# A change to a kernel

A Trainium2 kernel in raw Bass. Each change is traced through the code before it is run; then its result is given, and at the end why.

## The inputs

From the reference program:

~~~python
kernel_name = 'mk_seq_preln_d2_jaxref_r8_526a00'
~~~

The reference program's inputs, by name, type and shape:

~~~text
L0_attn_x: float32 [8, 256, 256]
L0_attn_weight_qkv: float32 [3072, 256]
L0_attn_weight_proj: float32 [256, 2048]
L0_ffn_weight: float32 [256, 256]
L0_ffn_bias: float32 [256]
L0_ffn_ln_gamma: float32 [256]
L0_ffn_ln_beta: float32 [256]
L1_attn_W_in: float32 [768, 256]
L1_attn_b_in: float32 [768]
L1_attn_W_out: float32 [256, 256]
L1_attn_b_out: float32 [256]
L1_ffn_wq_gate: int32 [704, 256]
L1_ffn_s_gate: float32 [704]
L1_ffn_wq_up: int32 [704, 256]
L1_ffn_s_up: float32 [704]
L1_ffn_wq_down: int32 [256, 704]
L1_ffn_s_down: float32 [256]
~~~

## The kernel

This version passes the check below. Parts that the changes do not touch are left out, as marked.

~~~python
from contextlib import ExitStack
import numpy as np
import concourse.bass as bass
from concourse import mybir
F32 = mybir.dt.float32
F32R = mybir.dt.float32r
I32 = mybir.dt.int32
ALU = mybir.AluOpType
ACT = mybir.ActivationFunctionType
AX = mybir.AxisListType
P = 128
NB = 8
S = 256
D = 256
KT = D // P
ST = S // P
NH = 16
NG = 4
DH = 128
J = NH // 2
HEADS_PER_GROUP = NH // NG
H = 64
SCALE = float(1.0 / np.sqrt(np.float32(DH)))
EPS = 1e-5
MASKED = -3.0e38
HID = 704
ZERO_POINT = 128.0
HT = -(-HID // P)
HLAST = HID - (HT - 1) * P
CH = 1024
NRAW = 7
PASSES = ((0, 0), (0, 1), (1, 0))
def build(nc, x_in, wk_in, wv_in, wq_in, wp_in, wt_in, gb_in, bias_in, bin_in, win_in, wout_in, wgu_in, sgu_in,
          wd_in, rope_in, out):
    with ExitStack() as ctx:
        def sb(name, shape, dt=F32):
            return ctx.enter_context(nc.sbuf_tensor(name, shape, dt))
        def sem(name):
            return ctx.enter_context(nc.semaphore(name))
        x = sb("x", [P, NB * ST, D])
        xn = sb("xn", [P, ST, D])
        xT = sb("xT", [P, 2, KT, S], F32R)
        big = sb("big", [P, 12 * CH], F32R)
        wk = big[:, 0:2 * CH].rearrange("p (a k n) -> p a k n", a=2, k=KT)
        wv = big[:, 2 * CH:4 * CH].rearrange("p (a k n) -> p a k n", a=2, k=KT)
        wq = big[:, 4 * CH:12 * CH].rearrange("p (c a k n) -> p c a k n", c=4, a=2, k=KT)
        wp = sb("wp", [P, 4, 2, 4, D], F32R)
        raw = sb("raw", [P, NRAW, CH])
        kT = sb("kT", [P, 2, NG, S], F32R)
        v = sb("v", [P, 2, ST, NG * DH], F32R)
        qT = sb("qT", [P, 2, 2, S], F32R)
        prob = sb("prob", [P, 2, 2, 3 * P])
# ... lines 53 to 59 stand in the diff
        stats = sb("stats", [P, ST, 6])
        moments = sb("moments", [P, ST, 2])
        rstd = sb("rstd", [P, ST])
        exponent = sb("exponent", [P, 4])
        ident = sb("ident", [P, P])
        lin_w = big[:, 0:6 * 512].rearrange("p (a k n) -> p a k n", a=2, k=KT)
        def gu_parts(ap):
            whole = 4 * (HID - HLAST)
            return (ap[:, 0:whole].rearrange("p (g k n) -> p g k n", g=2, k=KT),
                    ap[:, whole:4 * HID].rearrange("p (k g n) -> p k g n", k=KT, g=2))
# ... lines 70 to 109 left out
        scaled = (y, qkv[:, 0, 0, 0:2 * D].rearrange("p (t d) -> p t d", t=ST))
        q_bias = sb("q_bias", [P, 2])
        A_sb = sb("A_sb", [P, 2])
        l_moments = sb("linear_moments", [P, ST, 2])
# ... lines 114 to 120 left out
        biases = sb("biases", [P, 3, D])
# ... lines 122 to 141 left out
        bank = [ctx.enter_context(nc.psum_tensor(f"bank{i}", [P, 512], F32)) for i in range(8)]
        bM, bQ, bS0, bS1, bT0, bT1, bO, bY = bank
# ... lines 144 to 147 left out
        s_wsplit = sem("early_weights_split")
        s_whi = sem("early_weights_hi")
        s_wpool = sem("late_weights_split")
# ... lines 151 to 156 left out
        s_xTp = sem("xT_in_psum")
        s_xhi = sem("xT_hi")
        s_xlo = sem("xT_lo")
        s_kp = sem("k_in_psum")
# ... lines 161 to 163 left out
        s_vhi = sem("v_hi")
        s_vlo = sem("v_lo")
        s_qp = sem("q_in_psum")
        s_qhi = sem("q_hi")
        s_qlo = sem("q_lo")
# ... lines 169 to 175 stand in the diff
        s_pn1 = sem("probs_ready_head1")
        s_pTp = sem("pT_in_psum")
        s_pThi = sem("pT_hi")
# ... lines 179 to 261 left out
        s_gd = sem("down_in_psum")
        s_gsc = sem("down_scaled")
        s_ga = sem("gated_added")
        s_gl = sem("gated_last_pair_added")
# ... lines 266 to 270 left out
        s_out = sem("out_stored")
        x_v = x_in.rearrange("b (t p) d -> b p t d", p=P)
        out_v = out.rearrange("b (t p) d -> b p t d", p=P)
        EARLY = ["k", ("q", 0)]
        LATE = ["v", ("q", 1), ("p", 0), ("q", 2), ("p", 1), ("q", 3), ("p", 2), ("p", 3)]
# ... lines 276 to 285 left out
        def piece(src, room, first, last, rows=P):
# ... lines 287 to 291 left out
        LAYER_WEIGHTS = [
# ... lines 293 to 298 left out
        IN0, IN1, GU0, GU1, OUT, DOWN0, DOWN1 = range(7)
        LANDED = {IN0: (0, 16), IN1: (0, 16), OUT: (1, 48), GU0: (2, 64), GU1: (2, 64), DOWN0: (3, 48), DOWN1: (3, 48)}
        INTS = (GU0, GU1, DOWN0, DOWN1)
# ... lines 302 to 307 left out
        def wait_apart(eng, semaphore, value):
            eng.wait_ge(semaphore, value)
            if not isinstance(value, int):
                eng.sem_inc(s_carrier, 1)
        def ahead(n, j, steps):
            return (n, j + steps) if j + steps < J else (n + 1, j + steps - J)
        def ternary_bank(n):
            return bO if isinstance(n, int) and n == NB - 1 else bM
        def z_of(n):
            return z_parts[isinstance(n, int) and n == NB - 1]
        def f32(ap):
# ... lines 319 to 321 left out
        def _(sp):
            sp.dma_start(x[:, 0:ST, :], x_v[0]).then_inc(s_x[0], 16)
            for n, c in enumerate(CHUNKS):
                if n >= NRAW:
                    old = CHUNKS[n - NRAW]
                    sp.wait_ge(*((s_wsplit, EARLY.index(old) + 1) if old in EARLY else (s_wpool, LATE.index(old) + 1)))
                sp.dma_start(raw[:, n % NRAW, :], chunk_parts(c)[0]).then_inc(s_raw[n], 16)
                if n == 3:
                    sp.dma_start(x[:, ST:2 * ST, :], x_v[1]).then_inc(s_x[1], 16)
            sp.dma_start(raw_t, wt_in).then_inc(s_rawt, 16)
            for b in range(2, NB):
                sp.dma_start(x[:, ST * b:ST * (b + 1), :], x_v[b]).then_inc(s_x[b], 16)
            for dst, src in ((biases, bias_in), (b_in, bin_in), (gamma_beta, gb_in), (s_gu, sgu_in), (rope, rope_in)):
                sp.dma_start(dst[:], src).then_inc(s_tab, 16)
            sp.dma_start(s_shifted[HLAST:2 * HLAST], sgu_in[0:HLAST]).then_inc(s_tab, 16)
            sp.wait_ge(s_wsplit, len(EARLY))
            sp.wait_ge(s_wpool, len(LATE))
            sp.dma_start(raw_in, win_in).then_inc(s_rawl[0], 16)
            for e in range(2):
                rows = wout_in[:, 0:D].rearrange("(i e) n -> e i n", e=2)[e]
                sp.dma_start(raw_out[e * H:(e + 1) * H, 0:D], rows).then_inc(s_rawl[1], 16)
            sp.dma_start(raw_out[:, D:2 * D], wout_in[:, D:2 * D]).then_inc(s_rawl[1], 16)
            gu_cols, gu_first, gu_last = gu_parts(raw_gu.bitcast(I32)), wgu_in.rearrange("p (g k n) -> p g k n", g=2, k=KT), HID - HLAST
            for g in range(2):
                sp.dma_start(gu_cols[0][:, g], gu_first[:, g, :, 0:gu_last]).then_inc(s_rawl[2], 16)
                sp.dma_start(gu_cols[1][:, :, g], gu_first[:, g, :, gu_last:HID]).then_inc(s_rawl[2], 16)
            wd = raw_d.bitcast(I32).rearrange("p (i n) -> p i n", i=HT)
# ... lines 349 to 358 stand in the diff
            pool.memset(mask[:], 0.0).then_inc(s_const, 1)
            pool.memset(exponent[:, :], -0.5)
# ... lines 361 to 365 left out
            pool.affine_select(out=ident[:], in_=ident[:], compare_op=ALU.not_equal, fill=1.0, base=0,
                               pattern=[[-1, P]], channel_multiplier=1).then_inc(s_const, 1)
            pool.affine_select(out=mask[:, P:2 * P], in_=mask[:, P:2 * P], compare_op=ALU.is_ge, fill=MASKED,
                               base=0, pattern=[[-1, P]], channel_multiplier=1).then_inc(s_const, 1)
            def inv_std(call):
                wait_apart(pool, s_mo, call + 1)
                pool.tensor_scalar(variance[:, :], moments[:, :, 1], EPS, None, ALU.add).then_inc(s_var, 1)
# ... lines 373 to 377 left out
            def add_row(n, row):
                xs = x[:, bass.ds(ST * n, ST), :]
# ... lines 380 to 383 left out
            def k_rotate(n):
# ... lines 385 to 393 left out
                pool.tensor_tensor(k, k_cos[q], k_sin[q], ALU.add).then_inc(s_lr, 1)
            def q_rotate(n):
# ... lines 396 to 398 left out
                pool.tensor_tensor(q_sb[n % 2][:, 0, :].rearrange("p (t s) -> p t s", t=ST), q_cos, q_sin, ALU.add).then_inc(s_lqr, 1)
            def linear_scale(n):
                wait_apart(pool, s_lmo, n + 1)
                pool.tensor_scalar(l_variance[:, :], l_moments[:, :, 1], EPS, None, ALU.add).then_inc(s_lva, 1)
                pool.tensor_tensor(l_new[:, 0], l_moments[:, :, 0], minus_one[:, :], ALU.mult).then_inc(s_lva, 1)
                wait_apart(pool, s_lva, 2 * n + 2)
                pool.tensor_tensor(l_new[:, 1], l_variance[:, :], exponent[:, 0:ST], ALU.pow).then_inc(s_lrd, 1)
                wait_apart(pool, s_lrd, n + 1)
                at = bass.ds(ST * n, ST)
                pool.tensor_tensor(l_neg_mean[:, at], l_new[:, 0], ones[:, 0:ST], ALU.mult)
                pool.tensor_tensor(l_rstd[:, at], l_new[:, 1], ones[:, 0:ST], ALU.mult)
                pool.tensor_tensor(l_scale[:, 0, at], l_new[:, 1], ones[:, 0:ST], ALU.add)
                pool.tensor_tensor(l_scale[:, 1, at], l_new[:, 0], l_new[:, 1], ALU.mult).then_inc(s_lrs, 1)
# ... lines 412 to 421 left out
            def normalise(n, j):
                wait_apart(pool, s_ri, J * n + j + 1)
                for r, (a, b) in enumerate(((0, P), (P, 3 * P))):
                    m = pool.tensor_scalar(prob[:, j % 2, 0, a:b], prob[:, j % 2, 0, a:b], rowinv[:, j % 2, r:r + 1], None, ALU.mult)
                m.then_inc(s_pn0, 1)
            def late_lo(i):
                n = CHUNKS.index(LATE[i])
                hi, lo = chunk_parts(LATE[i])[1]
                pool.wait_ge(s_raw[n], 16)
                pool.wait_ge(s_wph, i + 1)
                pool.tensor_tensor(lo, raw[:, n % NRAW, :], f32(hi), ALU.subtract).then_inc(s_wpool, 1)
            def gated_weights_lo(n, part):
                src, (high, low), _ = LAYER_WEIGHTS[n]
                at = slice(part * HID // 2, (part + 1) * HID // 2)
                pool.wait_ge(s_qp, J * NB - 2)
                pool.wait_ge(s_lwhi, n + 1)
                pool.tensor_tensor(low[:, at], src[:, at], f32(high[:, at]), ALU.subtract).then_inc(s_gwlo, 1)
# ... lines 439 to 481 left out
            def linear(n):
# ... lines 483 to 491 left out
                if n == 4:
                    linear_scale(NB - 1)
# ... lines 494 to 504 stand in the diff
            for n in range(NB):
                linear(n)
            def finish(b, q):
                xs = x[:, bass.ds(ST * b, ST), :]
                wait_apart(pool, s_gsc, b + 1)
                pool.tensor_tensor(xs, xs, scaled[q][:, :, :], ALU.add).then_inc(s_ga, 1)
            pool.sem_inc(s_ga, 2)
            def gated(m, first, last):
# ... lines 513 to 525 left out
        def mm3(pe, out, lhs, rhs, first, last, passes=PASSES):
            for i, (a, b) in enumerate(passes):
                m = pe.matmul(out, lhs(a), rhs(b), start=first and i == 0, stop=last and i == len(passes) - 1,
                              skip_group_check=True)
            return m
        @block.tensor
        def _(pe):
            def transposes(out, src):
                for k in range(KT):
                    for t in range(ST):
                        m = pe.transpose(out[:, k * S + t * P:k * S + (t + 1) * P], src[:, t, k * P:(k + 1) * P], ident[:])
                return m
            def x_transpose(n):
                pe.wait_ge(s_xn, n + 1)
# ... lines 540 to 545 stand in the diff
                else:
                    pe.wait_ge(s_klo, 2 * n + 1)
                for i in range(2):
                    g = 2 * half + i
                    for k in range(KT):
                        m = mm3(pe, bM[:, i * S:(i + 1) * S], lambda a: wk[:, a, k, g * DH:(g + 1) * DH],
                                lambda a: xT[:, a, k, :], k == 0, k == KT - 1)
                m.then_inc(s_kp, 1)
            def v_project(n, t):
# ... lines 555 to 557 left out
                    pe.wait_ge(s_vlo, 2 * n + 1)
                for k in range(KT):
                    m = mm3(pe, bM[:, :], lambda a: xT[:, a, k, t * P:(t + 1) * P], lambda a: wv[:, a, k, :],
# ... lines 561 to 568 stand in the diff
                        m = mm3(pe, bQ[:, i * S:(i + 1) * S],
                                lambda a: wq[:, h // 4, a, k, (h % 4) * DH:(h % 4 + 1) * DH],
                                lambda a: xT[:, a, k, :], k == 0, k == KT - 1)
                m.then_inc(s_qp, 1)
            def scores(n, j):
                t, g = J * n + j, 2 * j // HEADS_PER_GROUP
                pe.wait_ge(s_qlo, t + 1)
                pe.wait_ge(s_klo, 2 * n + 1 + g // 2)
                first = isinstance(n, int) and n == 0 and j == 0
                if not first:
                    pe.wait_ge(s_mx, 2 * t)
# ... lines 580 to 599 left out
            def attend(n, j):
# ... lines 601 to 608 left out
                late = bO[:, :].rearrange("p (h s) -> p h s", h=2)[:, :, P:2 * P]
# ... lines 610 to 612 left out
            def out_project(n, j):
                pe.wait_ge(s_olo, J * n + j + 1)
                if j == 0 and not (isinstance(n, int) and n == 0):
                    pe.wait_ge(s_ya, n)
                for i in range(2):
                    h = 2 * j + i
                    for t in range(ST):
                        m = mm3(pe, bY[:, t * D:(t + 1) * D],
                                lambda a: oT[:, j % 2, a, i * S + t * P:i * S + (t + 1) * P],
# ... lines 622 to 633 stand in the diff
                    first = isinstance(n, int) and n == 0 and j == 0
                    if first:
                        v_project(n, 1)
                    if j < J - 2 or not last:
                        scores(*ahead(n, j, 2))
                    if j == 0 and not first:
                        v_project(n, 1)
                    if isinstance(n, int) and n == 0:
                        if j == 2:
                            pe.wait_ge(s_vlo, 2)
                            pe.wait_ge(s_abs, 1)
                            pe.matmul(bM[:, 0:1], ones[:, :], abs_sum[:, 0:1], start=True, stop=True).then_inc(s_absp, 1)
# ... lines 646 to 695 left out
            def linear_transpose(n):
# ... lines 697 to 701 left out
                transposes(bM, xn).then_inc(s_lT, 1)
            bKV = ((bS0, bS1), (bT0, bT1))
            def linear_kv(n, t):
                out = bKV[n % 2][t]
                pe.wait_ge(s_llo, n + 1)
                if n == 0:
                    pe.wait_ge(s_blo, 1)
                    pe.wait_ge(s_inlo, 2)
                    pe.wait_ge(s_mx, 2 * J * NB)
                elif n == 1:
                    pe.wait_ge(s_pTlo, 2 * J * NB)
                else:
                    pe.wait_ge(s_lkv, n - 1)
                for k in range(KT):
                    mm3(pe, out[:, :], lambda a: xTs[n % 2][:, a, k, t * P:(t + 1) * P], lambda a: lin_w[:, a, k, D:3 * D],
                        k == 0, False)
                pe.matmul(out[:, :], mean_rows, kv_bias, start=False, stop=True, skip_group_check=True).then_inc(s_kvp, 1)
            def linear_q(n):
                if n == 0:
                    pe.wait_ge(s_llo, 1)
                    pe.wait_ge(s_inlo, 2)
                    pe.wait_ge(s_qlo, J * NB)
# ... lines 724 to 759 left out
            def linear(n):
# ... lines 761 to 771 left out
                if n == NB - 1:
                    pe.wait_ge(s_los, 4)
                    pe.wait_ge(s_lAc, n)
                    pe.matmul(bO[:, 8:12], ones[:, :], lo_sums[:, :], start=True, stop=True).then_inc(s_lop, 1)
# ... lines 776 to 779 left out
            bG, bU, bD = (bS0, bT0), (bS1, bT1), (bQ, bO)
            def gated_transpose(b):
# ... lines 782 to 786 left out
                transposes(bM, xn).then_inc(s_gT, 1)
# ... lines 788 to 809 left out
            def down_project(m, i, weight_parts, half=None):
# ... lines 811 to 823 left out
                for b in range(2) if half is None else (half,):
                    if i == 0 and not (isinstance(m, int) and m == 0):
                        pe.wait_ge(s_gsc, 2 * m - 1 + b)
# ... lines 827 to 835 left out
                    if i == HT - 1:
                        mm.then_inc(s_gd, 1)
            def gated(m, first, last, weight_parts):
                for i in range(HT):
                    if not (first and i < 2):
# ... lines 841 to 843 left out
                    elif not first:
                        down_project(m - 1, HT - 2 + i, weight_parts)
                    if i in (2, 4) and not last:
                        gated_transpose(2 * m + 1 + i // 2)
            def keep_busy(count):
                for _ in range(count):
                    pe.transpose(bY[:, 0:P], ident[:], ident[:])
            pe.wait_ge(s_const, 4)
# ... lines 852 to 861 stand in the diff
            weights(0, late=1)
            v_project(0, 0)
            scores(0, 1)
            weights(0, late=2)
            q_project(0, 2)
# ... lines 867 to 891 left out
        def _(act):
            def hi(out, src, waits, done):
                act.wait_ge(*waits)
                act.activation(out, src, ACT.Copy).then_inc(done, 1)
            def early(i):
                n = CHUNKS.index(EARLY[i])
                act.wait_ge(s_raw[n], 16)
                act.activation(chunk_parts(EARLY[i])[1][0], raw[:, n % NRAW, :], ACT.Copy).then_inc(s_whi, 1)
            def late_hi(i):
                n = CHUNKS.index(LATE[i])
                act.wait_ge(s_raw[n], 16)
                act.activation(chunk_parts(LATE[i])[1][0], raw[:, n % NRAW, :], ACT.Copy).then_inc(s_wph, 1)
            def x_hi(n):
                hi(xT[:, 0].rearrange("p k s -> p (k s)"), bM[:, :], (s_xTp, n + 1), s_xhi)
            def k_hi(n, half):
                hi(kT[:, 0, 2 * half:2 * half + 2].rearrange("p g s -> p (g s)"), bM[:, :], (s_kp, 2 * n + half + 1), s_khi)
            def v_hi(n, t):
                hi(v[:, 0, t], bM[:, :], (s_vp, 2 * n + t + 1), s_vhi)
            def q_hi(n, j):
                hi(qT[:, 0].rearrange("p h s -> p (h s)"), bQ[:, :], (s_qp, J * n + j + 1), s_qhi)
            def pT_hi(n, j):
                t = J * n + j
                hi(pT0[:, 0], bT0[:, :], (s_pTp, 2 * t + 1), s_pThi)
                hi(pT1[:, 0], bT1[:, 0:2 * P], (s_pTp, 2 * t + 2), s_pThi)
            def o_hi(n, j):
# ... lines 917 to 932 stand in the diff
                            subtract_zero_point(GU0, 1)
                        if j == 1:
# ... lines 935 to 938 left out
                        if j == 3:
                            subtract_zero_point(GU1, 0)
                        if j == 4:
                            gated_weights_hi(GU1, 0)
                    if isinstance(n, int) and n == 0 and j + 4 < len(LATE):
                        late_hi(j + 4)
# ... lines 945 to 955 stand in the diff
                    if j == 4:
                        linear_x_hi(0, 0) if last else x_hi(n + 1)
                    if isinstance(n, int) and n == 0:
# ... lines 959 to 990 left out
            def late_layer_hi(n):
                src, (high, _), _ = LAYER_WEIGHTS[n]
                act.wait_ge(s_rawl[LANDED[n][0]], LANDED[n][1])
                if n in (DOWN0, DOWN1):
                    act.activation(high, src.bitcast(I32), ACT.Copy, bias=-ZERO_POINT).then_inc(s_lwhi, 1)
# ... lines 996 to 999 left out
                else:
                    act.activation(high, src, ACT.Copy).then_inc(s_lwhi, 1)
            def gated_weights_hi(n, half):
                src, (high, _), _ = LAYER_WEIGHTS[n]
                at = slice(half * HID, (half + 1) * HID)
                act.wait_ge(s_qp, J * (NB - 1) + 2)
# ... lines 1006 to 1009 left out
            def sum_lo(col, src, low):
                act.activation(src, f32(low), ACT.Abs, accum_out=lo_sums[:, col:col + 1]).then_inc(s_los, 1)
# ... lines 1012 to 1019 left out
            def subtract_zero_point(n, half):
                src = LAYER_WEIGHTS[n][0][:, half * HID:(half + 1) * HID]
                act.wait_ge(s_rawl[LANDED[n][0]], LANDED[n][1])
                act.activation(src, src.bitcast(I32), ACT.Copy, bias=-ZERO_POINT).then_inc(s_zero, 1)
# ... lines 1024 to 1039 left out
            def linear_residual(n):
                act.wait_ge(s_ln, n + 1)
                for t in range(ST):
                    xs = x[:, bass.ds(ST * n + t, 1), :].rearrange("p o d -> p (o d)")
                    m = act.activation(xs, xs, ACT.Identity, bias=l_scale[:, 1, ST * n + t:ST * n + t + 1],
                                       scale=l_scale[:, 0, ST * n + t:ST * n + t + 1])
# ... lines 1046 to 1061 left out
            def constants():
                act.wait_ge(s_ctp, 1)
                act.activation(rope[:, :, :, 1, :], bM[:, :].rearrange("p (f t s) -> p f t s", f=2, t=ST), ACT.Copy).then_inc(s_ctc, 1)
# ... lines 1065 to 1074 left out
            def linear_q(n):
# ... lines 1076 to 1080 left out
                act.activation(q_sb[n % 2][:, 1, :], bQ[:, S:2 * S], ACT.Identity, bias=q_bias[:, 1:2]).then_inc(s_lqe, 1)
            def linear_y(n):
# ... lines 1083 to 1085 left out
                act.activation(A_sb[:, :], bO[:, 0:2], ACT.Copy).then_inc(s_lAc, 1)
# ... lines 1087 to 1090 left out
                for e in range(2):
                    act.activation(yT[:, 0, e, :], q_sb[n % 2][:, e, :], ACT.Copy, scale=A_sb[:, e:e + 1]).then_inc(s_lyhi, 1)
# ... lines 1093 to 1117 left out
            def gated_silu(m, i):
# ... lines 1119 to 1123 left out
                act.activation(gate[rows, :], bG[i % 2][src_rows, :], ACT.Silu, scale=s_gu[src_rows, 0, i:i + 1]).then_inc(s_gs, 1)
# ... lines 1125 to 1128 left out
            def last_tile():
# ... lines 1130 to 1133 left out
                for b in range(2):
                    of = slice(b * S, (b + 1) * S)
                    act.activation(gate[low, of], bG[(HT - 1) % 2][0:HLAST, of], ACT.Silu,
                                   scale=s_gu[0:HLAST, 0, HT - 1:HT]).then_inc(s_zs, 1)
# ... lines 1138 to 1182 left out
        def _(dve):
            def x_tile(b, t):
                return x[:, bass.ds(ST * b + t, 1), :].rearrange("p o d -> p (o d)")
# ... lines 1186 to 1200 left out
            def lo(out, src, hi, waits, done):
                dve.wait_ge(*waits)
                dve.tensor_tensor(out, src, f32(hi), ALU.subtract).then_inc(done, 1)
            def early(i):
                n = CHUNKS.index(EARLY[i])
                hi, low = chunk_parts(EARLY[i])[1]
                dve.wait_ge(s_raw[n], 16)
                lo(low, raw[:, n % NRAW, :], hi, (s_whi, i + 1), s_wsplit)
            def x_apply(n):
                if not (isinstance(n, int) and n == 0):
                    dve.wait_ge(s_xTp, n)
                ln_apply(n, n).then_inc(s_xn, 1)
            def x_lo(n):
                lo(xT[:, 1].rearrange("p k s -> p (k s)"), bM[:, :], xT[:, 0].rearrange("p k s -> p (k s)"),
                   (s_xhi, n + 1), s_xlo)
            def k_lo(n, half):
                part = [kT[:, a, 2 * half:2 * half + 2].rearrange("p g s -> p (g s)") for a in range(2)]
                lo(part[1], bM[:, :], part[0], (s_khi, 2 * n + half + 1), s_klo)
            def v_lo(n, t):
                lo(v[:, 1, t], bM[:, :], v[:, 0, t], (s_vhi, 2 * n + t + 1), s_vlo)
            def q_lo(n, j):
                part = [qT[:, a].rearrange("p h s -> p (h s)") for a in range(2)]
                lo(part[1], bQ[:, :], part[0], (s_qhi, J * n + j + 1), s_qlo)
            def pT_lo(n, j, part):
                pT, src = ((pT0, bT0[:, :]), (pT1, bT1[:, 0:2 * P]))[part]
                lo(pT[:, 1], src, pT[:, 0], (s_pThi, 2 * (J * n + j) + part + 1), s_pTlo)
            def o_lo(n, j):
                lo(oT[:, j % 2, 1], bO[:, :], oT[:, j % 2, 0], (s_ohi, J * n + j + 1), s_olo)
            def row_max(n, j):
                t = J * n + j
                halves = bS0[:, :].rearrange("p (i b n) -> p i b n", i=2, b=2)
                wait_apart(dve, s_sp, 2 * t + 1)
                diagonal = mask[:, P:2 * P].rearrange("p (o n) -> p o n", o=1).to_broadcast([P, 2, P])
# ... lines 1234 to 1241 stand in the diff
                m.then_inc(s_mx, 1)
                wait_apart(dve, s_sc, t + 1)
# ... lines 1244 to 1256 stand in the diff
                m.then_inc(s_pn1, 1)
            def add_y(n):
                dve.wait_ge(s_yp, n + 1)
                xs = x[:, bass.ds(ST * n, ST), :].rearrange("p t d -> p (t d)")
                dve.tensor_tensor(xs, bY[:, :], xs, ALU.add).then_inc(s_ya, 1)
            def batch(n, last):
# ... lines 1263 to 1275 stand in the diff
                            ternary_apply(n - 1)
                        if j == 2:
                            ternary_lo(n - 1)
                        if j == 3:
                            add_bank(n - 1, bM, s_fp, s_fb, s_fa)
                    if j == 4:
                        linear_x_lo(0, 0) if last else x_lo(n + 1)
                    if j == 0 and not (isinstance(n, int) and n == 0):
# ... lines 1284 to 1295 left out
                    if j == J - 1 and not (isinstance(n, int) and n == 0) and not last:
                        linear_moments(n - 1)
                    if last:
                        if j == 3:
                            linear_apply(0)
                        if j == 5:
                            kv_bias_lo()
# ... lines 1303 to 1308 stand in the diff
                            linear_x_lo(1, 1)
                    if j == J - 1 and last:
                        k_cosine(0)
                        out_weights_lo()
# ... lines 1313 to 1319 stand in the diff
                    v_lo(n + 1, 0)
                    add_y(n)
            def ternary_weights(part):
                if part == 0:
                    dve.wait_ge(s_absp, 1)
                    dve.tensor_scalar(scale_eps[:, :], bM[:, 0:1], 1.0 / (D * D), EPS, ALU.mult, ALU.add).then_inc(s_half, 1)
                    dve.wait_ge(s_half, 1)
                    dve.tensor_scalar(half_scale[:, 0:1], scale_eps[:, :], 0.5, None, ALU.mult)
                    dve.tensor_scalar(half_scale[:, 1:2], scale_eps[:, :], -0.5, None, ALU.mult).then_inc(s_half, 1)
# ... lines 1329 to 1335 left out
                if part == 3:
                    dve.wait_ge(s_tpos, 2)
                    dve.tensor_scalar(tern.rearrange("p k n -> p (k n)"), ternary_neg[:, :], -1.0, None, ALU.mult).then_inc(s_tern, 1)
# ... lines 1339 to 1346 left out
            def linear_moments(n):
                wait_apart(dve, s_fa, n + 1)
                for t in range(ST):
                    m = dve.bn_stats(l_stats[:, t, :], x_tile(n, t))
                m.then_inc(s_lst, 1)
                wait_apart(dve, s_lst, n + 1)
                wait_apart(dve, s_lrs, n + 1)
                for t in range(ST):
                    m = dve.bn_aggr(l_moments[:, t, :], l_stats[:, t, :])
                m.then_inc(s_lmo, 1)
# ... lines 1357 to 1362 left out
            def ternary_moments(n):
# ... lines 1364 to 1372 left out
                dve.tensor_scalar(t_variance[:, :], t_moments[:, :, 1], 1.0 + EPS, EPS * EPS, ALU.mult, ALU.add).then_inc(s_fvar, 1)
# ... lines 1374 to 1381 left out
            def add_bank(n, out_bank, out_ready, residual_ready, done):
                dve.wait_ge(out_ready, n + 1)
                dve.wait_ge(residual_ready, n + 1)
                xs = x[:, bass.ds(ST * n, ST), :].rearrange("p t d -> p (t d)")
                dve.tensor_tensor(xs, out_bank[:, :], xs, ALU.add).then_inc(done, 1)
            def linear_apply(n):
                dve.wait_ge(s_lrs, n + 2)
                dve.wait_ge(*((s_xTp, NB) if n == 0 else (s_lT, n)))
# ... lines 1390 to 1397 left out
            def k_cosine(n):
# ... lines 1399 to 1402 left out
                dve.tensor_tensor(k_cos[q], k, cos, ALU.mult).then_inc(s_lkc, 1)
# ... lines 1404 to 1415 left out
            def linear_kv(n):
                dve.wait_ge(s_lr, n + 1)
                dve.wait_ge(s_lki, n + 1)
                if n > 0:
                    dve.wait_ge(s_lA, n)
                for t in range(ST):
                    m = dve.scalar_tensor_tensor(kv[:, t, :], k_sb[n % 2][:, t, :], k_inv[:, t:t + 1],
                                                 bKV[n % 2][t][:, D:2 * D], ALU.mult, ALU.mult)
                m.then_inc(s_lkv, 1)
            def linear_y_lo(n):
                for e in range(2):
                    dve.wait_ge(s_lyhi, 2 * n + e + 1)
                    m = dve.scalar_tensor_tensor(yT[:, 1, e, :], q_sb[n % 2][:, e, :], A_sb[:, e:e + 1],
                                                 f32(yT[:, 0, e, :]), ALU.mult, ALU.subtract)
                m.then_inc(s_lylo, 1)
# ... lines 1431 to 1439 stand in the diff
                    dve.wait_ge(s_lop, 1)
# ... lines 1441 to 1450 stand in the diff
                    ternary_lo(NB - 1)
# ... lines 1452 to 1459 stand in the diff
                    down_weights_lo(3 * D, HT * D, DOWN1)
                if n in (NB - 3, NB - 2):
                    ln_moments(n + 3, n + 3 - NB)
            def down_weights_lo(first, last, landed):
                dve.wait_ge(s_lwhi, landed + 1)
                dve.scalar_tensor_tensor(down_room[1][:, first:last], raw_d[:, first:last].bitcast(I32), -ZERO_POINT,
                                         f32(down_room[0][:, first:last]), ALU.add, ALU.subtract).then_inc(s_dwlo, 1)
            def gated_apply(b):
                if isinstance(b, int) and b == 0:
                    dve.wait_ge(s_lT, NB)
                else:
                    dve.wait_ge(s_gT, b)
                ln_apply(NB + b, b).then_inc(s_gn, 1)
            def gated_x_lo(b, m=0, q=None):
                q = b if q is None else q
                dve.wait_ge(s_ghi, b + 1)
                dve.tensor_tensor(xT4[:, m, 1, :, q * S:(q + 1) * S], bM[:, :].rearrange("p (k s) -> p k s", k=KT),
                                  f32(xT4[:, m, 0, :, q * S:(q + 1) * S]), ALU.subtract).then_inc(s_glo, 1)
            def hidden_tile(m, i):
# ... lines 1479 to 1484 left out
                if i < HT - 1:
                    up, scale, rows = bU[i % 2], s_gu[:, 1, i:i + 1], slice(0, P)
                else:
                    up, scale, rows = bG[i % 2], s_shifted[:, 1, i:i + 1], slice(HLAST, 2 * HLAST)
                dve.scalar_tensor_tensor(hidden[i % 2][rows, :], up[rows, :], scale[rows], gate[rows, :], ALU.mult,
                                         ALU.mult).then_inc(s_gh, 1)
# ... lines 1491 to 1498 left out
            def scale_down(b, q):
                dve.wait_ge(s_gd, b + 1)
                dve.wait_ge(s_ga, b + 1)
                for t in range(ST):
                    m = dve.tensor_tensor(scaled[q][:, t, :], bD[q][:, t * D:(t + 1) * D], biases[:, 2, :], ALU.mult)
                m.then_inc(s_gsc, 1)
            def last_tile():
# ... lines 1506 to 1508 left out
                for b in range(2):
                    of = slice(b * S, (b + 1) * S)
                    dve.wait_ge(s_zs, b + 1)
                    dve.scalar_tensor_tensor(hidden[(HT - 1) % 2][low, of], bG[(HT - 1) % 2][low, of],
                                             s_shifted[low, 1, HT - 1:HT], gate[low, of], ALU.mult, ALU.mult).then_inc(s_zh, 1)
# ... lines 1514 to 1546 left out
            bG, bU, bD = (bS0, bT0), (bS1, bT1), (bQ, bO)
# ... lines 1548 to 1551 left out
            early(0)
            x_lo(0)
            early(1)
            k_lo(0, 0)
            q_lo(0, 0)
# ... lines 1557 to 1566 stand in the diff
            for b in range(2, NB):
                dve.wait_ge(s_x[b], 16)
            with dve.Fori(1, NB - 1) as n:
                batch(n, False)
            batch(NB - 1, True)
            linear_apply(2)
# ... lines 1573 to 1579 stand in the diff
            ln_moments(NB + 2, 2)
            hidden_tile(0, 0)
            linear_y_lo(NB - 1)
            hidden_tile(0, 1)
            gated_apply(2)
            hidden_lo(0, 0)
            add_bank(NB - 1, bY, s_lo, s_lres, s_la)
            gated(0, True, False)
# ... lines 1588 to 1599 stand in the diff
    def tiles(w):
        return w.reshape(-1, P, w.shape[1]).transpose(1, 0, 2)
    def rows(*vectors):
        return np.ascontiguousarray(np.stack([np.broadcast_to(r, (P, r.shape[-1])) for r in vectors], 1))
    w = {k: np.asarray(a) for k, a in inputs.items()}
    qkv = w["L0_attn_weight_qkv"].reshape(NG, HEADS_PER_GROUP + 2, DH, D)
    proj = w["L0_attn_weight_proj"].T.reshape(4, 4, DH, D)
    last = {k: w[k].T for k in ("L1_ffn_wq_gate", "L1_ffn_wq_up", "L1_ffn_wq_down")}
# ... lines 1608 to 1615 left out
        "wk": tiles(qkv[:, HEADS_PER_GROUP].reshape(NG * DH, D).T),
        "wv": tiles(qkv[:, HEADS_PER_GROUP + 1].reshape(NG * DH, D).T),
        "wq": np.stack([tiles(qkv[g, :HEADS_PER_GROUP].reshape(-1, D).T) for g in range(NG)]),
# ... lines 1619 to 1643 left out
~~~

## The check

Each version is built for the chip and then run in the instruction-level simulator with its race detector on. The run must end, and the outputs must be finite and agree with the reference within bounds. A version can fail by a data race, a semaphore race, a deadlock, NaN or inf, wrong values, a read of memory that it has not written, or a refusal by the build. The simulator fills memory that was never written with NaN and refuses most reads of bytes that still belong to an earlier tile. The race detector takes semaphore waits and drains, with what follows from them, as order. Queue order serves between TensorE's matmuls and transposes, except in the row-tile case below; on another engine it does not order a compute instruction's write after an earlier compute instruction's read, whatever the distance. It also counts as data races, when nothing orders them, two engines on one PSUM bank and 32-partition quadrant, reads included; two matmuls from different row tiles of one tiling mode into one bank and quadrant; and two Pool instructions in which different Q7 cores both read or both write the same 16 partitions, the cores being counted from each operand's start partition. A wait on an engine's compute instruction covers its earlier compute instructions. Most reads of SBUF or PSUM bytes last written under another tensor's name are refused, padding included.

## Change 1, to the kernel above

~~~diff
--- before.py
+++ after.py
@@ -53,7 +53,6 @@
         pT0 = sb("pT0", [P, 2, 2 * S], F32R)
         pT1 = sb("pT1", [P, 2, 2 * P], F32R)
         oT = sb("oT", [P, 2, 2, 2 * S], F32R)
-        rowmax = sb("rowmax", [P, 4])
         negmax = sb("negmax", [P, 4])
         rowsum = sb("rowsum", [P, 4])
         rowinv = sb("rowinv", [P, 2, 4])
@@ -169,7 +168,6 @@
         s_sp = sem("scores_in_psum")
         s_sc = sem("scores_rows0_masked")
         s_mx = sem("rowmax_taken")
-        s_nm = sem("negmax_ready")
         s_ex = sem("exp_done")
         s_ri = sem("rowinv_ready")
         s_pn0 = sem("probs_ready_head0")
@@ -349,10 +347,13 @@
             sp.dma_start(wd[:, 0:HT - 1, :], wd_in[0:(HT - 1) * P, :].rearrange("(i p) n -> p i n", p=P)).then_inc(s_rawl[3], 16)
             for half in range(2):
                 sp.dma_start(wd[half * HLAST:(half + 1) * HLAST, HT - 1, :], wd_in[(HT - 1) * P:HID, :]).then_inc(s_rawl[3], 16)
-            for b in range(NB):
-                sp.wait_ge(*((s_ga, b + 3) if b < NB - 2 else (s_gl, b - NB + 3)))
+            for b in range(NB - 1):
+                sp.wait_ge(*((s_ga, b + 3) if b < NB - 2 else (s_gl, 1)))
                 sp.dma_start(out_v[b], x[:, ST * b:ST * (b + 1), :]).then_inc(s_out, 16)
-            sp.wait_ge(s_out, 16 * NB)
+            for t in range(ST):
+                sp.wait_ge(s_gl, t + 2)
+                sp.dma_start(out_v[NB - 1][:, t:t + 1], x[:, ST * (NB - 1) + t:ST * (NB - 1) + t + 1, :]).then_inc(s_out, 16)
+            sp.wait_ge(s_out, 16 * (NB + 1))
         @block.gpsimd
         def _(pool):
             pool.memset(ident[:], 0.0).then_inc(s_const, 1)
@@ -494,11 +495,11 @@
                 if n < NB - 1:
                     linear_bias(n + 1)
                 if n == 1:
-                    linear_scale(NB - 2)
+                    gated_weights_lo(GU1, 1)
                 if n == 2:
                     ternary_bias(NB - 1)
                 if n == 3:
-                    gated_weights_lo(GU1, 1)
+                    linear_scale(NB - 2)
                 if n == 5:
                     gated_weights_lo(GU1, 2)
                     gated_weights_lo(GU1, 3)
@@ -540,6 +541,26 @@
                 if not (isinstance(n, int) and n == 0):
                     pe.wait_ge(*((s_ctc, 1) if isinstance(n, int) and n == 1 else (s_fa, n - 1)))
                 transposes(bM, xn).then_inc(s_xTp, 1)
+            def first_products(out, lhs, rhs, early_passes, late_passes, waits):
+                for passes in (early_passes, late_passes):
+                    if passes is late_passes:
+                        pe.wait_ge(*waits)
+                    for i in range(2):
+                        for k in range(KT):
+                            for p, (a, b) in enumerate(passes):
+                                m = pe.matmul(out[:, i * S:(i + 1) * S], lhs(a, i, k), rhs(b, k),
+                                              start=passes is early_passes and k + p == 0,
+                                              stop=passes is late_passes and k == KT - 1, skip_group_check=True)
+                return m
+            def first_k():
+                pe.wait_ge(s_xhi, 1)
+                pe.wait_ge(s_wsplit, 1)
+                first_products(bM, lambda a, i, k: wk[:, a, k, i * DH:(i + 1) * DH], lambda a, k: xT[:, a, k, :],
+                               ((0, 0), (1, 0)), ((0, 1),), (s_xlo, 1)).then_inc(s_kp, 1)
+            def first_q():
+                pe.wait_ge(s_whi, 2)
+                first_products(bQ, lambda a, i, k: wq[:, 0, a, k, i * DH:(i + 1) * DH], lambda a, k: xT[:, a, k, :],
+                               ((0, 0), (0, 1)), ((1, 0),), (s_wsplit, 2)).then_inc(s_qp, 1)
             def k_project(n, half):
                 if half == 0:
                     pe.wait_ge(s_xlo, n + 1)
@@ -561,8 +582,7 @@
                             k == 0, k == KT - 1)
                 m.then_inc(s_vp, 1)
             def q_project(n, j):
-                if not (isinstance(n, int) and n == 0 and j == 0):
-                    pe.wait_ge(s_qlo, J * n + j)
+                pe.wait_ge(s_qlo, J * n + j)
                 for i in range(2):
                     h = 2 * j + i
                     for k in range(KT):
@@ -622,12 +642,9 @@
                                 lambda a: wp[:, h // 4, a, h % 4, :], h == 0 and t == 0, h == NH - 1)
                 if j == J - 1:
                     m.then_inc(s_yp, 1)
-            def weights(n, early=0, late=0):
-                if isinstance(n, int) and n == 0:
-                    if early:
-                        pe.wait_ge(s_wsplit, early)
-                    if late:
-                        pe.wait_ge(s_wpool, late)
+            def weights(n, late=0):
+                if isinstance(n, int) and n == 0 and late:
+                    pe.wait_ge(s_wpool, late)
             def batch(n, last):
                 for j in range(J):
                     p_transpose(n, j)
@@ -852,10 +869,8 @@
             keep_busy(20)
             x_transpose(0)
             keep_busy(8)
-            weights(0, early=1)
-            k_project(0, 0)
-            weights(0, early=2)
-            q_project(0, 0)
+            first_k()
+            first_q()
             k_project(0, 1)
             scores(0, 0)
             q_project(0, 1)
@@ -917,16 +932,20 @@
                 hi(oT[:, j % 2, 0], bO[:, :], (s_op, J * n + j + 1), s_ohi)
             def exps(n, j):
                 t = J * n + j
-                act.wait_ge(s_nm, t + 1)
+                act.wait_ge(s_mx, 2 * t + 2)
                 for i in range(2):
                     for r, (a, b) in enumerate(((0, P), (P, 3 * P))):
-                        m = act.activation(prob[:, j % 2, i, a:b], prob[:, j % 2, i, a:b], ACT.Exp, scale=SCALE,
+                        m = act.activation(prob[:, j % 2, i, a:b], prob[:, j % 2, i, a:b], ACT.Exp, scale=-1.0,
                                            bias=negmax[:, 2 * i + r:2 * i + r + 1],
                                            accum_out=rowsum[:, 2 * i + r:2 * i + r + 1])
                 m.then_inc(s_ex, 1)
             def batch(n, last):
                 for j in range(J):
                     pT_hi(n, j)
+                    first = isinstance(n, int) and n == 0 and j == 0
+                    if first:
+                        v_hi(n, 1)
+                        q_hi(n, 3)
                     if last:
                         if j == 0:
                             subtract_zero_point(GU0, 0)
@@ -945,11 +964,11 @@
                     if j == 0 and isinstance(n, int) and n == 0:
                         act.wait_ge(s_rawt, 16)
                         act.activation(abs_w, raw_t, ACT.Abs, accum_out=abs_sum[:, 0:1]).then_inc(s_abs, 1)
-                    if j == 0:
+                    if j == 0 and not first:
                         v_hi(n, 1)
                     if j in (5, 6) and not last:
                         k_hi(n + 1, j - 5)
-                    if j < J - 3 or not last:
+                    if not first and (j < J - 3 or not last):
                         q_hi(*ahead(n, j, 3))
                     if j == 2 and not (isinstance(n, int) and n == 0):
                         ternary_hi(n - 1)
@@ -1234,8 +1253,8 @@
                 dve.tensor_tensor(prob[:, j % 2, :, 0:P], halves[:, :, 0], diagonal, ALU.add).then_inc(s_sc, 1)
                 def sum_and_max(i, r, src, other):
                     a, b = ((0, P), (P, 3 * P))[r]
-                    return dve.tensor_tensor_reduce(prob[:, j % 2, i, a:b], src, other, 1.0, MASKED,
-                                                    ALU.add, ALU.max, rowmax[:, 2 * i + r:2 * i + r + 1])
+                    return dve.tensor_tensor_reduce(prob[:, j % 2, i, a:b], src, other, -SCALE, -MASKED,
+                                                    ALU.add, ALU.min, negmax[:, 2 * i + r:2 * i + r + 1])
                 wait_apart(dve, s_sp, 2 * t + 2)
                 for i in range(2):
                     m = sum_and_max(i, 1, bS1[:, i * S:(i + 1) * S], mask[:, :])
@@ -1244,13 +1263,12 @@
                 for i in range(2):
                     m = sum_and_max(i, 0, halves[:, i, 1], prob[:, j % 2, i, 0:P])
                 m.then_inc(s_mx, 1)
-                dve.wait_ge(s_mx, 2 * t + 2)
-                dve.tensor_scalar(negmax[:, :], rowmax[:, :], -SCALE, None, ALU.mult).then_inc(s_nm, 1)
-            def normalise(n, j):
+            def invert_sums(n, j):
                 t = J * n + j
                 dve.wait_ge(s_ex, t + 1)
                 dve.reciprocal(rowinv[:, j % 2, :], rowsum[:, :]).then_inc(s_ri, 1)
-                dve.wait_ge(s_ri, t + 1)
+            def normalise(n, j):
+                dve.wait_ge(s_ri, J * n + j + 1)
                 for r, (a, b) in enumerate(((0, P), (P, 3 * P))):
                     m = dve.tensor_scalar(prob[:, j % 2, 1, a:b], prob[:, j % 2, 1, a:b],
                                           rowinv[:, j % 2, 2 + r:3 + r], None, ALU.mult)
@@ -1263,13 +1281,19 @@
                 for j in range(J):
                     pT_lo(n, j, 0)
                     pT_lo(n, j, 1)
+                    first = isinstance(n, int) and n == 0 and j == 0
+                    if first:
+                        v_lo(n, 1)
+                        q_lo(n, 3)
                     if j < J - 2 or not last:
                         row_max(*ahead(n, j, 2))
-                    if j == 0:
+                        if not first:
+                            normalise(*ahead(n, j, 1))
+                    if j == 0 and not first:
                         v_lo(n, 1)
                     if j in (5, 6) and not last:
                         k_lo(n + 1, j - 5)
-                    if j < J - 3 or not last:
+                    if not first and (j < J - 3 or not last):
                         q_lo(*ahead(n, j, 3))
                     if not (isinstance(n, int) and n == 0):
                         if j == 1:
@@ -1303,6 +1327,7 @@
                             linear_apply(1)
                             o_lo(n, j)
                         if j == 6:
+                            invert_sums(n, J - 1)
                             normalise(n, J - 1)
                             q_products(0)
                             o_lo(n, j)
@@ -1313,7 +1338,7 @@
                     if j == J - 1:
                         o_lo(n, j)
                     if j < J - 3 or not last:
-                        normalise(*ahead(n, j, 2))
+                        invert_sums(*ahead(n, j, 2))
                     if j < J - 3 or j < J - 1 and not last:
                         o_lo(n, j)
                 if not last:
@@ -1431,9 +1456,11 @@
             def linear(n):
                 linear_x_lo(n + 1, (n + 1) % 2) if n + 1 < NB else gated_x_lo(0)
                 linear_y_lo(n - 1)
-                if n >= NB - 2:
-                    gated_apply(n + 2 - NB)
+                if n == NB - 1:
+                    gated_apply(1)
                 k_cosine(n)
+                if n == NB - 2:
+                    gated_apply(0)
                 if n < NB - 2:
                     linear_apply(n + 2)
                 if n == NB - 1:
@@ -1441,10 +1468,11 @@
                     dve.tensor_reduce(lo_sum[:, :], bO[:, 8:12], AX.X, ALU.add).then_inc(s_lor, 1)
                     dve.wait_ge(s_lor, 1)
                     dve.tensor_scalar(lo_flag[:, :], lo_sum[:, :], 0.0, None, ALU.is_gt).then_inc(s_flag, 1)
+                    linear_kv(n)
+                    gated_x_lo(1)
                 q_products(n)
-                if n == NB - 1:
-                    gated_x_lo(1)
-                linear_kv(n)
+                if n < NB - 1:
+                    linear_kv(n)
                 if n == 1:
                     ternary_apply(NB - 1)
                 if n == 2:
@@ -1452,8 +1480,8 @@
                 if n == 3:
                     add_bank(NB - 1, bO, s_fp, s_fb, s_fa)
                 add_bank(n - 1, bY, s_lo, s_lres, s_la)
-                if n == 3:
-                    linear_moments(NB - 1)
+                if n in (2, 3):
+                    linear_moments(NB + n - 4)
                 if n == 4:
                     down_weights_lo(0, 3 * D, DOWN0)
                 if n == 5:
@@ -1557,10 +1585,12 @@
             k_lo(0, 1)
             row_max(0, 0)
             q_lo(0, 1)
+            invert_sums(0, 0)
             normalise(0, 0)
             v_lo(0, 0)
             row_max(0, 1)
             q_lo(0, 2)
+            invert_sums(0, 1)
             normalise(0, 1)
             batch(0, False)
             dve.wait_ge(s_tab, 16 * 6)
@@ -1573,7 +1603,6 @@
             linear_kv(0)
             add_y(NB - 1)
             ternary_moments(NB - 1)
-            linear_moments(NB - 2)
             for n in range(1, NB):
                 linear(n)
             dve.wait_ge(s_gn, 2)
@@ -1588,12 +1617,18 @@
             with dve.Fori(1, NB // 2 - 1) as m:
                 gated(m, False, False)
             gated(NB // 2 - 1, False, True)
-            for q in range(2):
-                b = NB - 2 + q
-                scale_down(b, q)
-                dve.wait_ge(s_gsc, b + 1)
-                xs = x[:, ST * b:ST * (b + 1), :]
-                dve.tensor_tensor(xs, xs, scaled[q][:, :, :], ALU.add).then_inc(s_gl, 1)
+            b = NB - 2
+            scale_down(b, 0)
+            dve.wait_ge(s_gsc, b + 1)
+            xs = x[:, ST * b:ST * (b + 1), :]
+            dve.tensor_tensor(xs, xs, scaled[0][:, :, :], ALU.add).then_inc(s_gl, 1)
+            b = NB - 1
+            dve.wait_ge(s_gd, b + 1)
+            dve.wait_ge(s_ga, b + 1)
+            for t in range(ST):
+                dve.tensor_tensor(scaled[1][:, t, :], bD[1][:, t * D:(t + 1) * D], biases[:, 2, :], ALU.mult).then_inc(s_gsc, 1)
+                dve.wait_ge(s_gsc, b + t + 1)
+                dve.tensor_tensor(x_tile(b, t), x_tile(b, t), scaled[1][:, t, :], ALU.add).then_inc(s_gl, 1)
 def kernel(**inputs):
     import concourse.bacc as bacc
     from concourse.bass_utils import run_bass_kernel_spmd
~~~

### Trace

1. The hunks in order.
 - SBUF: `rowmax` goes. Semaphore `s_nm` goes.
 - SP: output stores for b 0..6, then batch 7 in two halves on `s_gl` 2 and 3; final wait 16*9.
 - Pool: in `linear(n)`, `linear_scale(NB - 2)` moves from n=1 to n=3, and `gated_weights_lo(GU1, 1)` from n=3 to n=1.
 - PE: `first_products`, `first_k`, `first_q` on bM and bQ; `q_project` loses its j=0 exemption; `weights` loses `early`.
 - ACT: `exps` waits `s_mx`, scale -1.0; `v_hi(0,1)` and `q_hi(0,3)` move up.
 - DVE: `sum_and_max` scales by -SCALE and takes min into `negmax`; `normalise` splits into `invert_sums` and a later `normalise`; `v_lo`/`q_lo` move for the first trip; linear-phase reordering; the tail is split per t.

2. Softmax arithmetic. `tensor_tensor_reduce(prob, src, other, -SCALE, -MASKED, ALU.add, ALU.min, negmax)` writes prob = (src+other)*(-SCALE), provided the scale applies to the op0 result, as the 1.0 before it suggests. A masked element becomes -3e38 * -0.088 = +2.65e37, finite. The min starts at +3e38 and yields -SCALE*max. `exp(-1.0*prob + negmax)` is exp(SCALE*s - SCALE*max). For r=0, `other` is prob[0:P], holding raw masked scores from the `s_sc` add (bS0 half 0 plus diagonal), which is unscaled, so scaling occurs once. The r=1 call reads bS1 and `mask`, both raw. Values agree.

3. `exps` ordering. `act.wait_ge(s_mx, 2 * t + 2)`: `m.then_inc(s_mx, 1)` fires twice per t, the second after the r=0 calls. A wait on an engine's compute instruction covers its earlier compute instructions, so all four negmax columns are written. WAR: the next row_max writes `negmax` while exps(t) reads it. Formerly `negmax` was written by the tensor_scalar after `s_mx`, and `rowmax` was DVE-private. Now negmax is written at r=1 of row_max(t+1), early. Is exps(t) done by then? In the batch at trip j, `row_max(n, j+2)` follows `invert_sums(n, j+1)` of the previous trip, which waits `s_ex` t+1. So exps(j+1) is complete before row_max(j+2). At the start: row_max(0,0), q_lo, invert_sums(0,0), row_max(0,1), invert_sums(0,1), then row_max(0,2). Closed by `dve.wait_ge(s_ex, t + 1)`.

4. `rowsum` and `rowinv`. invert_sums(t) reads rowsum after `s_ex`; exps(t+1) writes rowsum once `s_mx` reaches 2(t+1)+2, which follows row_max(t+1) on DVE. Off TensorE, queue order does not order a compute instruction's write after an earlier compute instruction's read, so does the reciprocal's completion reach ACT? The `s_mx` increment is on a later DVE instruction than the reciprocal, and a wait on it covers earlier ones. Closed. `rowinv[:, j % 2]` is written by invert_sums(t) while normalise(t-2) reads it: DVE's own read is the one before row_max(t), and Pool's read is signalled by `s_pn0`. In trip j, order is pT_lo(j), row_max(j+2), normalise(j+1), ..., invert_sums(j+2), which writes slot j%2. Readers of slot j%2 are normalise(j) on DVE and Pool. pT_lo(j,·) waited for `s_pThi` 2t+2, after `s_pTp`, after transposes of p(j), which need `s_pn0` and `s_pn1`; so both are complete. Closed by pT_lo's waits.

5. `prob[:, j % 2]`: row_max(j+2) writes slot j%2 after pT_lo(j), whose chain covers the transposes of prob(j). Closed the same way. normalise(j+1) uses slot (j+1)%2 and waits `s_ri` t+1, with exps ordered before `s_ri`. Closed.

6. Which normalise calls run? normalise(0,0) and normalise(0,1) in the prologue. Trip j=0 of batch 0 is `first`, so none: (0,1) already done. Trip 1 gives (0,2), ..., trip 7 gives ahead(0,7,1) = (1,0). Batch 1 trip 0: (1,1), since first is false. invert_sums(1,1) came at batch 0 trip 7, ahead 2. Last batch: trips 0..5 give j+1 = 1..6; trip 6 gives 7 explicitly. invert_sums: guard `j < J - 3 or not last` gives trips 0..4, j+2 = 2..6; trip 6 does 7. But normalise(6) is at trip 5 after `row_max` 7, with invert_sums(6) at trip 4: fine. row_max(7) at trip 5 precedes invert_sums(7) and follows invert_sums(6). Counts reach all 64.

7. Does this make a cycle? PE needs `s_pn1` for p(j+1) at trip j+1. DVE does normalise(j+1) after row_max(j+2), which needs scores(j+2). PE order per trip is `p_transpose(n, j)`, then scores(j+2) before p_transpose(j+1). scores(j+2) needs `s_qlo` t+1 for j+2: q_lo(j+3) is at trip j, so q_lo(j+2) at trip j-1. For the first trip scores(0,2) needs q_lo(0,2), in the prologue. Closed.

8. First-trip moves. ACT does v_hi(0,1), q_hi(0,3) before exps(0,2); DVE does v_lo(0,1), q_lo(0,3) after pT_lo, before row_max(0,2). PE at j=0 runs p_transpose, `v_project(n, 1)`, scores(0,2), with q_project(0,3) somewhere in left-out lines 622–633's neighbourhood. The printed diff context shows `batch` starting with `p_transpose(n, j)` and line 634 following at `first = ...`; between them nothing is printed as missing beyond the hunk. After scores(0,2) is consistent with no dependency on row_max(0,2): PE does not wait on it before q_project unless attend intervenes. attend(0,0) waits pT_lo, done earlier. out_project waits `s_olo`, and o_lo(0,0) comes after invert_sums(0,2) on DVE, later than q_lo(0,3).ACT's o_hi also sits later than q_hi in the old order, so any project placed after it would already have stalled. Does not cycle on the printed lines.

9. `first_products`. For bM: early pass i=0, k=0, p=0 has start=True, writing columns 0..255; then i=1, k=0, p=0 start=True on columns 256..511 of the same bank. The Trainium skill's PSUM page says start clears written-bits for the whole 2 KiB bank over the quadrants. After i=0's early products are done, i=1's start clears i=0's bits. Then the late passes at i=0 have start=False, bits clear: the first late matmul (k=0) overwrites the partial sum instead of adding. The old `mm3` completed i=0 fully before i=1 started, so the clearing was harmless there. Is a start perhaps suppressed for i=1? `start=passes is early_passes and k + p == 0` contains no i. `skip_group_check=True` silences the group check. So columns 0..255 of bM keep only wk hi × xT lo, summed over k.

10. Follow the loss: k_hi(0,0) copies bM, so group 0's kT for batch 0 is about 2^-12 of its size; group 1 is right. first_q does likewise: head 0's q keeps only wq lo × xT hi. Head 0 to 3 scores of batch 0 collapse to near zero, so attention there is nearly uniform. The result is finite.

11. The rest, briefly. `first_q` wait on `s_whi` 2 covers hi of q chunk; xT lo was waited for in first_k. `q_project(0,1)` waits `s_qlo` 1. bQ at first_q is fresh. Stores: `s_gl` goes 1, 2, 3, waits 1, 2, 3; `s_out` totals 7+2 = 9 increments of 16. `s_gsc` at b=7: scale_down(6) brings 7, then 8 at t=0 and 9 at t=1; waits b+t+1 = 8, 9. Same-engine reads are covered. Any PE or Pool wait on `s_gsc` 8 is past its last use in the printed lines.

12. Linear phase. linear_moments(6) now runs at n=2 after add_bank(1), linear_moments(7) at n=3; it waits `s_fa` n+1 = 7, from batch's add_bank or n=2's earlier lines, and `s_lrs` 7. linear_scale(6) at Pool n=3 waits `s_lmo` 7; linear_apply(6) at n=4 waits `s_lrs` 8, as `n + 2`, needing linear_scale(7) at Pool n=4. `linear_kv(7)` before q_products(7) has its own waits. Nothing failing shows.

13. Forecast: the certain fault is the cleared partial sum in bM and bQ, on every schedule since TensorE writes land in issue order. Nothing raises an error; outputs for batch 0 are finite but wrong in four to five heads' scores, and attention error of that size should exceed the bounds of a kernel that keeps three product passes. Wrong values are expected.

Verdict before the run: it gives wrong values (chance of passing: 5 in 100).

### Result

The version failed with a data race.

~~~text
PsumBankConflict: PSUM bank conflict (core 0): PE WRITE(bank0) and the earlier DVE READ(bank0) both use PSUM bank 0, partitions 0-31, and nothing orders them: the earlier instruction is DVE instruction #8 and engine PE is only synchronized with DVE instructions through #7.
Prior Instruction I-4706 : DVE TensorTensor wait:S[xT_hi]>=1 out=[dt.float32r@xT_set+512:[[1024, 128], [1, 512]]] in=[dt.float32@bank0_set:[[512, 128], [1, 512]], dt.float32@xT_set:[[1024, 128], [1, 512]]] op=AluOpType.subtract  update:S[xT_lo]++1
Current Instruction I-617 :  PE Matmult wait:S[early_weights_split]>=1 out=[dt.float32@bank0_set:[[512, 128], [1, 256]]] in=[dt.float32r@xT_set:[[1024, 128], [1, 256]], dt.float32r@big_set:[[12288, 128], [1, 128]]] start_tensor_calc=True stop_tensor_calc=False tile_size=(128, 128) tile_position=(0, 0) 
~~~

## Trying a fix

The message sets PE Matmult I-617 against DVE TensorTensor I-4706 on bank0, which is `bM`. I-4706 is `x_lo(0)`: it waits `xT_hi` 1, reads the transposed x from `bM`, subtracts xT hi and raises `xT_lo`. I-617 waits `early_weights_split` 1 and writes the first 256 columns: it is the first product of `first_k`. `early(0)` raises that count before `x_lo(0)` runs, so PE knows DVE only through #7, and the read is #8. The old `k_project(0, 0)` waited `s_xlo` first; `first_k` postpones that wait to its late pass. Waiting earlier would undo the early start, so these products need a bank other than `bM`, read there by `k_hi` and `k_lo`. `bO` is unused so far. Steps 9 and 10 also hold: the second half's start clears the first half's bits, in both helpers.

~~~diff
--- before.py
+++ after.py
@@ -310,4 +310,6 @@
         def ahead(n, j, steps):
             return (n, j + steps) if j + steps < J else (n + 1, j + steps - J)
+        def k_bank(n, half):
+            return bO if isinstance(n, int) and n == 0 and half == 0 else bM
         def ternary_bank(n):
             return bO if isinstance(n, int) and n == NB - 1 else bM
@@ -550,5 +552,5 @@
                             for p, (a, b) in enumerate(passes):
                                 m = pe.matmul(out[:, i * S:(i + 1) * S], lhs(a, i, k), rhs(b, k),
-                                              start=passes is early_passes and k + p == 0,
+                                              start=passes is early_passes and i + k + p == 0,
                                               stop=passes is late_passes and k == KT - 1, skip_group_check=True)
                 return m
@@ -556,5 +558,5 @@
                 pe.wait_ge(s_xhi, 1)
                 pe.wait_ge(s_wsplit, 1)
-                first_products(bM, lambda a, i, k: wk[:, a, k, i * DH:(i + 1) * DH], lambda a, k: xT[:, a, k, :],
+                first_products(k_bank(0, 0), lambda a, i, k: wk[:, a, k, i * DH:(i + 1) * DH], lambda a, k: xT[:, a, k, :],
                                ((0, 0), (1, 0)), ((0, 1),), (s_xlo, 1)).then_inc(s_kp, 1)
             def first_q():
@@ -920,5 +922,5 @@
                 hi(xT[:, 0].rearrange("p k s -> p (k s)"), bM[:, :], (s_xTp, n + 1), s_xhi)
             def k_hi(n, half):
-                hi(kT[:, 0, 2 * half:2 * half + 2].rearrange("p g s -> p (g s)"), bM[:, :], (s_kp, 2 * n + half + 1), s_khi)
+                hi(kT[:, 0, 2 * half:2 * half + 2].rearrange("p g s -> p (g s)"), k_bank(n, half)[:, :], (s_kp, 2 * n + half + 1), s_khi)
             def v_hi(n, t):
                 hi(v[:, 0, t], bM[:, :], (s_vp, 2 * n + t + 1), s_vhi)
@@ -1235,5 +1237,5 @@
             def k_lo(n, half):
                 part = [kT[:, a, 2 * half:2 * half + 2].rearrange("p g s -> p (g s)") for a in range(2)]
-                lo(part[1], bM[:, :], part[0], (s_khi, 2 * n + half + 1), s_klo)
+                lo(part[1], k_bank(n, half)[:, :], part[0], (s_khi, 2 * n + half + 1), s_klo)
             def v_lo(n, t):
                 lo(v[:, 1, t], bM[:, :], v[:, 0, t], (s_vhi, 2 * n + t + 1), s_vlo)
~~~

`x_lo(0)` keeps `bM` to itself: the next PE write there is `k_project(0, 1)`, behind `s_klo` 1, which follows both `x_lo(0)` and the reads of `bO`. `attend` writes `bO` later still. One start per bank clears both halves' bits, so the second half overwrites first and then adds, as `out_project` already does in `bY`. No semaphore count changes. The remaining risk is a fault hidden in the reordered linear phase or in left-out lines. Chance of passing: 84 in 100.

The patched version passed the check.

The run confirms that the products in `bO` remove the conflict and bring no new one; the patched version was not run on a chip. This cures the fault and gives up no overlap. The changed `start=` hunk was never run alone, so it is not proven. "these products need a bank other than `bM`" is too strict: the transposed x could move instead. "Steps 9 and 10 also hold" claims too much: step 10's 2^-12 has no printed basis, and no printed run showed the wrong values.

## Why change 1 failed

The old `k_project(0, 0)` began with `pe.wait_ge(s_xlo, n + 1)`, so nothing overwrote `bM` before DVE's read. The rule that two engines on one bank and quadrant need an order is in the check and in the Trainium skill's PSUM page.

On a chip. The fault can do harm where the two accesses meet: that page gives `PSUM_COLLISION` and mostly wrong data for colliding reads, and a late read would find products in place of x.

The trace in hindsight. Step 9 examined `bM` only for written-bits. Step 11 stated that "bQ at first_q is fresh", but no step asked who still read `bM` at `first_k`. The printed `x_lo` reads `bM[:, :]`, and `k_project` shows the `s_xlo` wait that `first_k` postpones.

Step 9's clearing follows from the Trainium skill's PSUM page, where a start clears the bits of the whole bank. The failing run stopped on the race, and the patched version changed the start condition too. So no printed run shows whether the lost partial sums would have failed the check.

Step 10's 2^-12 has no printed basis. Step 13's "four to five heads" is four: head 0 is already among heads 0 to 3. Step 13's "Nothing raises an error" holds for the cleared bits but not for this version, since the race detector stopped the run. Step 8 calls lines 622 to 633 left out; they stand in the diff, and no `q_project(0, 3)` is among them.

Step 12 is wrong that `linear_apply(6)` needs `linear_scale(7)`: `linear_moments(6)` must pass its wait for `s_lrs` 7 before `linear_scale(6)` can run, so `linear_scale(6)`, at Pool n=3, brings the 8.

To carry over. When a first matmul into a PSUM bank is issued earlier by moving a wait behind it, list every other engine that may still read or write that bank, and check that the remaining waits cover those accesses as well as the operands.
